# A change to a kernel

A Trainium2 kernel in raw Bass. Each change is traced through the code before it is run; then its result is given, and at the end why.

## The inputs

From the reference program:

~~~python
kernel_name = 'mk_vit_tower_d1_tok_img768_r4_dde462'
~~~

The reference program's inputs, by name, type and shape:

~~~text
x: float32 [2, 3, 64, 64]
L0_tok_ln_gamma: float32 [144]
L0_tok_ln_beta: float32 [144]
L0_tok_W: float32 [144, 192]
L0_tok_b: float32 [192]
L0_attn_W_attn: float32 [192, 576]
L0_attn_b_attn: float32 [576]
L0_attn_W_proj: float32 [192, 192]
L0_attn_b_proj: float32 [192]
L0_ffn_router_w: float32 [192, 4]
L0_ffn_router_b: float32 [4]
L0_ffn_w1: float32 [4, 192, 192]
L0_ffn_b1: float32 [4, 192]
L0_ffn_w2: float32 [4, 192, 192]
L0_ffn_b2: float32 [4, 192]
~~~

## The kernel

This version passes the check below. Parts that the changes do not touch are left out, as marked.

~~~python
import concourse.bass as bass
from concourse import mybir
from contextlib import ExitStack
def vit_tower(nc, x, tok_gamma, tok_beta, tok_w, tok_b, w_attn, b_attn, w_proj, b_proj,
              router_w, router_b, w1, b1, w2, b2, out):
    fp32 = mybir.dt.float32
    fp32r = mybir.dt.float32r
    bf16 = mybir.dt.bfloat16
    ALU = mybir.AluOpType
    ACT = mybir.ActivationFunctionType
    AX = mybir.AxisListType
    P = 128
    B, C, IMG, _ = x.shape
    PATCH = 4
    SHIFT = PATCH // 2
    G = IMG // PATCH
    ROWS = C * PATCH
    KINDS = 3
    FK = ROWS * PATCH
    F = KINDS * FK
    FB = F - P
    D = tok_w.shape[1]
    DB = D - P
    S = G * G
    TPB = S // P
    NT = B * TPB
    TOK = B * S
    H = 12
    HS = D // H
    HG = 4
    NG = H // HG
    UNITS = B * NG
    PAIRS = H // 2
    SLOT = 4 * HS
    NE, HID = router_w.shape[1], w1.shape[2]
    NH = NE * HID
    HC = NH // P
    TOK_EPS = 1e-5
# ... lines 39 to 46 stand in the diff
        def sb(name, shape, dt=fp32):
            return ctx.enter_context(nc.sbuf_tensor(name, shape, dt))
        def sem(name):
            return ctx.enter_context(nc.semaphore(name))
# ... lines 51 to 56 left out
        tokw_b = sb("tokw_b", [P, D])
# ... lines 58 to 75 stand in the diff
        b2_hi = sb("b2_hi", [P, D], fp32r)
        b2_lo = sb("b2_lo", [P, D], fp32r)
        ident = sb("ident", [P, P])
        ident_r = sb("ident_r", [P, P], fp32r)
# ... lines 80 to 86 stand in the diff
        first_wins = sb("first_wins", [P, TPB, NE])
        stats = sb("stats", [P, NT, 6])
# ... lines 89 to 107 stand in the diff
        onehot_t = sb("onehot_t", [P, TOK], fp32r)
        hidden = sb("hidden", [P, B, HC, S])
        skip = sb("skip", [P, NT, D])
        result = sb("result", [P, NT, D])
# ... lines 112 to 135 stand in the diff
            n = BIG.index(what)
            return n % 2, n // 2
        def small_use(what):
            w = 0 if what in SMALL[0] else 1
            return w, SMALL[w].index(what)
# ... lines 141 to 145 left out
        tokw_in, qkvw_in, projw_in, rw_in = sem("tokw_in"), sem("qkvw_in"), sem("projw_in"), sem("rw_in")
        projb_in, h_biased = sem("projb_in"), sem("h_biased")
        w1_in, w2_in, b2_in = sem("w1_in"), sem("w2_in"), sem("b2_in")
        gb_in = sem("gb_in")
        consts = sem("consts")
        idents = sem("idents")
        ones_set = sem("ones_set")
        ftb_full, ftb_done = sem("ftb_full"), sem("ftb_done")
        stats_done, aggr_done = sem("stats_done"), sem("aggr_done")
# ... lines 155 to 158 left out
        xn_done = sem("xn_done")
        ft_done = sem("ft_done")
        hi_done, lo_done = sem("hi_done"), sem("lo_done")
        turn_full = sem("turn_full")
        turned = [sem(f"turned{g}") for g in range(NG)]
        max_split = sem("max_split")
        maxt_done = sem("maxt_done")
# ... lines 166 to 178 stand in the diff
        xhi_done, xagain_done, xlo_done = sem("xhi_done"), sem("xagain_done"), sem("xlo_done")
# ... lines 180 to 185 left out
        big_full = [sem(f"big_full{i}") for i in range(2)]
        small_full = [sem(f"small_full{i}") for i in range(2)]
        h_in, h_out, logit_in, max_done = sem("h_in"), sem("h_out"), sem("logit_in"), sem("max_done")
        warm_set, recip_done, proj_zero = sem("warm_set"), sem("recip_done"), sem("proj_zero")
        block = ctx.enter_context(nc.Block())
        def qk_area(t):
            if t == NT - 1:
                return small[small_use(("qkv", t))[0]][:, 0:2 * D]
            return big[big_use(("qkv", t))[0]][:, 0:2 * D]
        def v_area(t):
# ... lines 196 to 201 stand in the diff
                return small_full[w], n + 1
# ... lines 203 to 209 left out
        def cols(t):
            return slice(P * t, P * t + P)
# ... lines 212 to 215 left out
        def load_chunks(queue, dst, rows, done, blocks=1):
            for c, p0, r0, r1 in ((0, 0, 0, P), (1, 0, P, D), (1, DB, P, D)):
                d = dst[p0:p0 + r1 - r0, c, :]
                if blocks > 1:
                    d = d.rearrange("d (e n) -> d e n", e=blocks)
                queue.dma_start(d, rows(slice(r0, r1))).then_inc(done, 16)
        @block.sync
        def _(sp):
# ... lines 224 to 230 left out
            sp.wait_ge(tokw_zero, 1)
            sp.dma_start(tokw_b[0:FB, :], planes[P // 16:]).then_inc(tokw_in, 16)
            sp.wait_ge(patches_done, 4)
# ... lines 234 to 247 stand in the diff
            sp.dma_start(w2_sb[:], w2.rearrange("e n d -> (e n) d").rearrange("(c p) d -> p c d", p=P))\
                .then_inc(w2_in, 16)
# ... lines 250 to 263 stand in the diff
                sp.wait_ge(result_done, t + 1)
                sp.dma_start(out[t // TPB, cols(t % TPB), :], result[:, t, :]).then_inc(out_done, 16)
            sp.wait_ge(out_done, 16 * NT)
        @block.gpsimd
        def _(pool):
            step = [0]
            def link(ins):
                step[0] += 1
                ins.then_inc(pool_step, 1)
                pool.wait_ge(pool_step, step[0])
# ... lines 274 to 276 left out
            nc.gpsimd.tensor_copy(ident_b[:], ident[:]).then_inc(idents, 1)
            link(nc.gpsimd.memset(minus_half[:], -0.5))
# ... lines 279 to 296 stand in the diff
            link(nc.gpsimd.memset(expert_rows[:], 0.0))
            ev = expert_rows[:].rearrange("e (f n) -> e f n", f=NE)
# ... lines 299 to 301 left out
            def rstds(t0, t1):
                n_rstd[0] += 1
                pool.wait_ge(var_done, n_rstd[0])
                nc.gpsimd.tensor_tensor(rstd[:, t0:t1], var_eps[:, t0:t1], minus_half[:, 0:t1 - t0], ALU.pow).then_inc(rstd_done, 1)
# ... lines 306 to 318 left out
            def bias_added(b):
                pool.wait_ge(projb_in, 16)
                pool.wait_ge(xn_done, NT + TPB * b + TPB)
                s = slice(TPB * b, TPB * b + TPB)
                nc.gpsimd.tensor_tensor(h[:, s, :], h[:, s, :], projb[:].unsqueeze(1).to_broadcast([P, TPB, D]),
# ... lines 324 to 346 stand in the diff
                    skips(n)
        @block.scalar
        def _(act):
# ... lines 350 to 370 left out
            def small_in(what):
                w, n = small_use(what)
                act.wait_ge(small_full[w], n + 1)
                return w
            def tok_turned(t):
# ... lines 376 to 384 stand in the diff
                nc.scalar.activation(xt[DB:, 3, c], xt[DB:, 1, c].bitcast(fp32), ACT.Copy)\
                    .then_inc(xagain_done, t1 - t0)
            def split_high(t):
# ... lines 388 to 393 left out
                nc.scalar.activation(halves[:, t % 2, 0:H, 1:3, :], q.unsqueeze(2).to_broadcast([P, H, 2, HS]),
                                     ACT.Copy).then_inc(hi_done, 1)
                nc.scalar.activation(halves[:, t % 2, H:2 * H, 1:4:2, :],
                                     k.unsqueeze(2).to_broadcast([P, H, 2, HS]), ACT.Copy).then_inc(hi_done, 1)
# ... lines 398 to 404 stand in the diff
                    if g == 0:
# ... lines 406 to 425 left out
            def gelu(n):
                b, c = n // (HC // 2), n % (HC // 2) * 2
                a, _ = big_use(("hidden", b))
                act.wait_ge(hidden_full, n + 1)
# ... lines 430 to 446 stand in the diff
                        act.wait_ge(ffn_rows_zero, 3)
# ... lines 448 to 461 stand in the diff
                    values_in(n)
                if stage == "turn":
                    turned_halves(n)
                if stage == "max_t":
                    max_rows(n)
# ... lines 467 to 477 stand in the diff
        def _(dve):
            step = [0]
            def link(ins):
                step[0] += 1
                ins.then_inc(dve_step, 1)
                dve.wait_ge(dve_step, step[0])
            def small_in(what):
                w, n = small_use(what)
                dve.wait_ge(small_full[w], n + 1)
                return w
            def big_in(what):
                a, n = big_use(what)
                dve.wait_ge(big_full[a], n + 1)
# ... lines 491 to 496 stand in the diff
            dve.wait_ge(idents, 1)
            nc.vector.tensor_copy(ident_r[:], ident[:]).then_inc(idents, 1)
            nc.vector.memset(projw[:], 0.0).then_inc(proj_zero, 1)
# ... lines 500 to 516 left out
            def variances(t0, t1, eps):
                ts = range(t0, t1)
                stats_of[0] += t1 - t0
                dve.wait_ge(stats_done, stats_of[0])
                for t in ts:
                    nc.vector.bn_aggr(mv[:, t, :], stats[:, t, :]).then_inc(aggr_done, 1)
                dve.wait_ge(aggr_done, stats_of[0])
                nc.vector.tensor_scalar(var_eps[:, t0:t1], mv[:, t0:t1, 1], eps, None,
                                        ALU.add).then_inc(var_done, 1)
# ... lines 526 to 529 left out
            def tok_rows(t):
                w, _ = small_use(("tok", t))
                return small[w][:, 0:D]
            def low_halves(lo, w, hi, c):
# ... lines 534 to 545 stand in the diff
                for t in range(t0, t1):
                    nc.vector.tensor_scalar(xn[:, t, 0:width], src(t), mv[:, t, 0:1], rstd[:, t:t + 1],
                                            ALU.subtract, ALU.mult).then_inc(xn_done, 1)
# ... lines 549 to 560 left out
            def maxima(u):
# ... lines 562 to 576 left out
                high, low = (max_parts[:, p, :, :, :, c].rearrange("p i n o -> p i o n") for c in range(2))
                link(nc.vector.tensor_copy(high, whole))
# ... lines 579 to 588 stand in the diff
                s = slice(TPB * b, TPB * b + TPB)
                nc.vector.tensor_tensor(h[:, s, :], small[w][:, 0:TPB * D].rearrange("p (t d) -> p t d", t=TPB),
                                        h[:, s, :], ALU.add).then_inc(h_out, 1)
# ... lines 592 to 594 left out
            def route(b):
# ... lines 596 to 612 left out
            def last_sum(t):
                w = small_in(("y", t))
# ... lines 615 to 624 stand in the diff
                                    ALU.subtract).then_inc(bias_split, 1)
            nc.vector.memset(xt[0:DB, 3, :].bitcast(fp32), 1.0).then_inc(ones_set, 1)
            def tok_turned(t):
                dve.wait_ge(gb_in, 16 * 4)
                dve.wait_ge(ones_set, 1)
# ... lines 630 to 635 stand in the diff
            for t in range(TPB):
                token_stats(t)
# ... lines 638 to 640 left out
            for stage, n in ORDER:
# ... lines 642 to 646 left out
                if stage == "tok" and n < TPB:
                    variances(n, n + 1, EPS)
                if (stage, n) == ("tok", TPB - 1):
# ... lines 650 to 655 stand in the diff
                    dve.wait_ge(h_in, TPB * (n + 1))
# ... lines 657 to 685 stand in the diff
                        low_halves(w1_lo, w1_sb, w1_hi, n).then_inc(weights_lo, 1)
# ... lines 687 to 695 left out
                if stage == "turn":
# ... lines 697 to 703 stand in the diff
                if stage == "route":
# ... lines 705 to 710 left out
        def _(pe):
# ... lines 712 to 723 stand in the diff
            def ready(what):
                w, n = small_use(what)
                if n:
                    pe.wait_ge(*read_by(SMALL[w][n - 1]))
                return w
            def big_ready(what):
                a, n = big_use(what)
                if n:
                    last = BIG[2 * (n - 1) + a]
                    pe.wait_ge(*read_by(last))
                    if last[0] == "qkv":
                        pe.wait_ge(v_done, last[1] + 1)
                    if last[0] == "turn":
                        pe.wait_ge(turned[1], last[1] + 1)
                        pe.wait_ge(turned[2], last[1] + 1)
                return a
            def mm(o, l, r, start=True, stop=True, **k):
                return nc.tensor.matmul(o, l, r, start=start, stop=stop, **k)
# ... lines 742 to 754 stand in the diff
            def rows_out(what, xa, xb, wa, wb, width):
                w = ready(what)
                t = what[1]
# ... lines 758 to 774 stand in the diff
                pe.wait_ge(lo_done, 2 * t + 2)
                pe.wait_ge(hi_done, 2 * t + 2)
                pe.wait_ge(slots_set, 3)
                for g in range(NG):
                    for i in range(4):
                        n = PAIRS * (i // 2) + 2 * g + i % 2
                        last = nc.tensor.transpose(
# ... lines 782 to 821 left out
            def shifted_scores(u):
# ... lines 823 to 828 left out
                for k0, j in ((P, 0), (P, 2), (0, 1), (0, 0), (0, 3), (0, 2), (P, 1), (P, 3)):
# ... lines 830 to 834 left out
                    last = mm(place(j, k0), qk(hd, 1, b, k0, k0 + P), qk(hd, 0, b, k0, S),
                              skip_group_check=True)
                    if (k0, j) == (P, 2):
                        last.then_inc(even_shifted, 1)
                last.then_inc(big_full[a], 1)
# ... lines 840 to 864 stand in the diff
                s = slice(S * b, S * b + S)
# ... lines 866 to 869 left out
            def mask_experts(n):
                b, c0 = n // (HC // 2), n % (HC // 2) * 2
# ... lines 872 to 894 left out
            keep_warm(START)
# ... lines 896 to 904 stand in the diff
                    pe.wait_ge(ftb_done, n + 1)
# ... lines 906 to 919 stand in the diff
                        ready(("v", n))
                    qkv(n, v_area(n), 2 * D, 3 * D).then_inc(v_ready(n)[0], 1)
# ... lines 922 to 928 stand in the diff
# ... lines 929 to 933 left out
                if stage == "proj":
# ... lines 935 to 950 stand in the diff
                            last = mm(o, xt[:, k, cols(TPB * n + i)], rws, start=(j == 0), stop=(j == 4))
                    last.then_inc(small_full[w], 1)
# ... lines 953 to 993 left out
~~~

## The check

Each version is built for the chip and then run in the instruction-level simulator with its race detector on. The run must end, and the outputs must be finite and agree with the reference within bounds. A version can fail by a data race, a semaphore race, a deadlock, NaN or inf, wrong values, a read of memory that it has not written, or a refusal by the build. The simulator fills memory that was never written with NaN and refuses most reads of bytes that still belong to an earlier tile. The race detector takes semaphore waits and drains, with what follows from them, as order. Queue order serves between TensorE's matmuls and transposes, except in the row-tile case below; on another engine it does not order a compute instruction's write after an earlier compute instruction's read, whatever the distance. It also counts as data races, when nothing orders them, two engines on one PSUM bank and 32-partition quadrant, reads included; two matmuls from different row tiles of one tiling mode into one bank and quadrant; and two Pool instructions in which different Q7 cores both read or both write the same 16 partitions, the cores being counted from each operand's start partition. A wait on an engine's compute instruction covers its earlier compute instructions. Most reads of SBUF or PSUM bytes last written under another tensor's name are refused, padding included.

## Change 1, to the kernel above

~~~diff
--- before.py
+++ after.py
@@ -39,8 +39,9 @@
     EPS = 1e-5
     SCALE = float(HS) ** -0.5
     MASKED = -1e30
-    START = 30
-    FILL = {("tok_t", 1): 2, ("tok", 1): 6}
+    START = 34
+    FILL = {("tok_t", 1): 2, ("tok", 1): 5}
+    PREFILL = {("max_t", 0): 3}
     OFF = float(2 ** 30)
     ctx = ExitStack()
     with ctx:
@@ -58,18 +59,16 @@
         gb_a = sb("gb_a", [P, 2])
         gb_b = sb("gb_b", [FB, 2])
         qkvw = sb("qkvw", [P, 2, 3 * D])
-        qkvw_hi = sb("qkvw_hi", [P, 2, 3 * D], fp32r)
-        qkvw_lo = sb("qkvw_lo", [P, 2, 3 * D], fp32r)
         rw = sb("rw", [P, 2, NE])
         rw_hi = sb("rw_hi", [P, 2, NE], fp32r)
         rw_lo = sb("rw_lo", [P, 2, NE], fp32r)
         w1_sb = sb("w1_sb", [P, 2, NH])
         w1_hi = sb("w1_hi", [P, 2, NH], fp32r)
         w1_lo = sb("w1_lo", [P, 2, NH], fp32r)
-        NB1, NB2 = 3 * D // DB, NH // DB
-        bias_in = sb("bias_in", [DB, NB1 + NB2 + 1])
-        bias_parts = sb("bias_parts", [DB, 2, NB1 + NB2 + 1], fp32r)
-        projw = sb("projw", [P, NG, TPB, D])
+        NB = NH // DB
+        bias_in = sb("bias_in", [DB, NB + 1])
+        bias_parts = sb("bias_parts", [DB, 2, NB + 1], fp32r)
+        projw = sb("projw", [P, 2, D])
         projb = sb("projb", [P, D])
         w2_sb = sb("w2_sb", [P, HC, D])
         b2_sb = sb("b2_sb", [NE, D])
@@ -80,7 +79,6 @@
         ident_b = sb("ident_b", [P, P], bf16)
         later = sb("later", [P, P], bf16)
         expert_rows = sb("expert_rows", [NE, NH])
-        ones = sb("ones", [P, TPB + 1, HS])
         warm = sb("warm", [P, 512], bf16)
         first_act = sb("first_act", [P, 1])
         minus_half = sb("minus_half", [P, TPB])
@@ -89,19 +87,23 @@
         mv = sb("mv", [P, NT, 2])
         var_eps = sb("var_eps", [P, NT])
         rstd = sb("rstd", [P, NT])
-        xn = sb("xn", [P, NT, D])
+        xn = sb("xn", [P, NT, 2 * P])
+        xf = sb("xf", [P, 2, TOK])
         xt = sb("xt", [P, 4, TOK], fp32r)
         ft_a = sb("ft_a", [P, TOK])
         ft_b = sb("ft_b", [P, TOK])
         h = sb("h", [P, NT, D])
         halves = sb("halves", [P, 2, 2 * H, 4, HS], fp32r)
         qk_t = sb("qk_t", [P, NG, 4, TOK], fp32r)
-        v_aug = sb("v_aug", [P, NT, 2 * H + 1, HS])
+        v_aug = sb("v_aug", [P, NT, H, 2, HS])
         neg_max = sb("neg_max", [P, 2, TPB, HG])
         max_parts = sb("max_parts", [P, 2, TPB, 2, 2, SLOT], fp32r)
         probs = sb("probs", [P, 2, HG * (S + P)])
-        recip = sb("recip", [P, 2, P])
-        ctx_t = sb("ctx_t", [P, B, NG, P])
+        QB = S // 32
+        ctx_q = sb("ctx_q", [P, 2, QB, 2, HS])
+        recip = sb("recip", [P, 2, QB])
+        ctx_n = sb("ctx_n", [P, 2, QB, 2, HS])
+        ctx_t = sb("ctx_t", [P, B, 2, S])
         best = sb("best", [P, NT])
         tie = sb("tie", [P, NT, NE])
         onehot = sb("onehot", [P, NT, NE])
@@ -112,24 +114,25 @@
         big = [ctx.enter_context(nc.psum_tensor(f"big{i}", [P, 3 * 512], fp32)) for i in range(2)]
         small = [ctx.enter_context(nc.psum_tensor(f"small{i}", [P, 512], fp32)) for i in range(2)]
         ORDER = [(stage, int(n)) for stage, n in (use.split() for use in (
-            "tok_t 0, tok_t 1, tok 0, tok 1, x2_t 0, x2_t 1, qkv 0, tok_t 2, tok_t 3, qkv 1, high 0, low 0,"
-            "tok 2, tok 3, v 0, low 1, weights 0, v 1, xn 1, turn 0, turn 1, x2_t 2, x2_t 3,"
-            "scores 0, high 1, qkv 2, low 2, v 2, max_t 0, scores 1, expo 0, qkv 3, low 3, max_t 1, turn 2,"
-            "scores 2, v 3, pv 0, turn 3, max_t 2, expo 1,"
-            "scores 3, expo 2, pv 1, max_t 3, scores 4, expo 3, pv 2, max_t 4,"
-            "scores 5, expo 4, proj 0, max_t 5, weights 1, norm 0, pv 3, weights 2, expo 5, pv 4, x3_t 0, pv 5,"
-            "route 0, hidden 0, onehot_t 0, proj 1, more 0, mask 0, mask 1, more 1, mask 2,"
+            "tok_t 0, tok_t 1, tok 0, tok 1, x2_t 0, x2_t 1, qkv 0, tok_t 2, qkv 1, low 0, v 0, low 1,"
+            "tok 2, tok 3, turn 0, xn 1, v 1, turn 1, scores 0, x2_t 2, x2_t 3, high 0, qkv 2, low 2, v 2,"
+            "max_t 0, scores 1, expo 0, qkv 3, low 3, max_t 1, turn 2,"
+            "scores 2, v 3, pv 0, turn 3, max_t 2, expo 1, high 1,"
+            "scores 3, expo 2, high 2, pv 1, max_t 3, scores 4, expo 3, pv 2, max_t 4,"
+            "scores 5, expo 4, proj 0, max_t 5, weights 0, norm 0, pv 3, weights 1, x3_t 0, weights 2, expo 5, pv 4,"
+            "route 0, hidden 0, pv 5, onehot_t 0, more 0, proj 1, mask 0, mask 1, more 1, mask 2,"
             "norm 1, y 0, x3_t 1, y 1, route 1, hidden 1, onehot_t 1,"
             "more 2, mask 3, mask 4, more 3, mask 5, y 2, y 3").split(","))]
-        BIG_STAGES = ("qkv", "turn", "scores", "expo", "x3_t", "hidden")
-        SMALL_STAGES = ("tok_t", "tok", "x2_t", "max_t", "pv", "proj", "route", "onehot_t", "y")
-        BIG = [use for use in ORDER if use[0] in BIG_STAGES and use != ("qkv", NT - 1)]
+        BIG_STAGES = ("qkv", "turn", "scores", "expo", "hidden")
+        SMALL_STAGES = ("tok", "x2_t", "max_t", "pv", "proj", "route", "onehot_t", "y")
+        BIG = [use for use in ORDER if (use[0] in BIG_STAGES and use != ("qkv", NT - 1)) or use == ("x3_t", 1)]
         def small_bank(use):
-            if use[0] in ("tok_t", "tok", "x2_t", "y"):
+            if use[0] in ("tok", "x2_t", "y") or use in (("tok_t", 0), ("tok_t", 1)):
                 return use[1] % 2
-            return int(use[0] == "pv" and use[1] not in (NG, UNITS - 1) or
-                       use in (("max_t", UNITS - 1), ("route", 0), ("onehot_t", 0), ("qkv", NT - 1)))
-        SMALL = [[use for use in ORDER if (use[0] in SMALL_STAGES or use in (("qkv", NT - 1), ("v", NT - 1)))
+            return int(use[0] == "pv" and use[1] < NG or
+                       use in (("max_t", UNITS - 1), ("x3_t", 0), ("route", 0), ("onehot_t", 0), ("qkv", NT - 1)))
+        SMALL = [[use for use in ORDER if (use[0] in SMALL_STAGES or use in
+                                           (("tok_t", 0), ("tok_t", 1), ("x3_t", 0), ("qkv", NT - 1), ("v", NT - 1)))
                   and small_bank(use) == w]
                  for w in range(2)]
         def big_use(what):
@@ -166,13 +169,14 @@
         slots_set = sem("slots_set")
         exp_done = sem("exp_done")
         causal_done = sem("causal_done")
-        pv_out = sem("pv_out")
+        pv_read, ctx_scaled, pv_out = sem("pv_read"), sem("ctx_scaled"), sem("pv_out")
         qk_full = sem("qk_full")
         hidden_full = sem("hidden_full")
         v_done = sem("v_done")
-        qkvw_hi_done, qkvw_lo_done = sem("qkvw_hi_done"), sem("qkvw_lo_done")
+        qkvw_zero, xn_tail, xf_done = sem("qkvw_zero"), sem("xn_tail"), sem("xf_done")
+        fta_full = sem("fta_full")
         weights_hi, weights_lo = sem("weights_hi"), sem("weights_lo")
-        bias_loaded, bias_split, bias_rows = sem("bias_loaded"), sem("bias_split"), sem("bias_rows")
+        bias_loaded, bias_split = sem("bias_loaded"), sem("bias_split")
         tokw_zero, rows_zero, ffn_rows_zero = sem("tokw_zero"), sem("rows_zero"), sem("ffn_rows_zero")
         bias_zero, bias_hi, expert_in = sem("bias_zero"), sem("bias_hi"), sem("expert_in")
         expert_set, rw_rows_in = sem("expert_set"), sem("rw_rows_in")
@@ -196,6 +200,23 @@
             if t == NT - 1:
                 return small[small_use(("v", t))[0]][:, 0:D]
             return big[big_use(("qkv", t))[0]][:, 512:512 + D]
+        def x3_area(b):
+            if b == 0:
+                w, _ = small_use(("x3_t", 0))
+                return small[w][:, :].rearrange("p (t n) -> p t n", t=TPB)
+            a, _ = big_use(("x3_t", b))
+            return big[a][:, 0:2 * 512].rearrange("p (t n) -> p t n", t=TPB)[:, :, 0:2 * P]
+        def x3_ready(b):
+            if b == 0:
+                w, n = small_use(("x3_t", 0))
+                return small_full[w], n + 1
+            a, n = big_use(("x3_t", b))
+            return big_full[a], n + 1
+        def xn_count(stage, n):
+            return {("tok_t", 0): 1, ("tok_t", 1): 2, ("x2_t", 0): 3, ("x2_t", 1): 4, ("tok_t", 2): 6,
+                    ("x2_t", 2): 7, ("x2_t", 3): 8}[stage, n]
+        def stats_count(n):
+            return n + (TPB if n < TPB else NT) + 1
         def qk_ready(t):
             if t == NT - 1:
                 w, n = small_use(("qkv", t))
@@ -234,14 +255,14 @@
             for t in (0, 2):
                 regroup(sp, t)
             sp.dma_start(tokw_b[FB:FB + 1, :], tok_b.rearrange("(a n) -> a n", a=1)).then_inc(tokw_in, 16)
-            load_chunks(sp, qkvw, lambda r: w_attn[r], qkvw_in)
+            sp.dma_start(qkvw[:, 0, :], w_attn[0:P]).then_inc(qkvw_in, 16)
+            sp.dma_start(qkvw[0:DB, 1, :], w_attn[P:D]).then_inc(qkvw_in, 16)
+            sp.wait_ge(qkvw_zero, 1)
+            sp.dma_start(qkvw[DB:DB + 1, 1, :], b_attn.rearrange("(a n) -> a n", a=1)).then_inc(qkvw_in, 16)
             w1_v = w1.rearrange("e d n -> d e n")
             load_chunks(sp, w1_sb, lambda r: w1_v[r], w1_in, NE)
             sp.wait_ge(bias_split, 1)
-            sp.wait_ge(rows_zero, 3)
-            for i in range(2):
-                sp.dma_start(qkvw_lo[NE + i:NE + i + 1, 1, :].bitcast(fp32),
-                             bias_parts[:, i, 0:NB1].bitcast(fp32)).then_inc(bias_rows, 16)
+            sp.wait_ge(rows_zero, 2)
             sp.dma_start(projb[:], b_proj.rearrange("(a n) -> a n", a=1).to_broadcast([P, D])).then_inc(projb_in, 16)
             load_chunks(sp, rw, lambda r: router_w[r], rw_in)
             sp.dma_start(b2_sb[:], b2).then_inc(b2_in, 16)
@@ -250,14 +271,14 @@
             sp.wait_ge(proj_zero, 1)
             heads = w_proj.rearrange("(g j d) n -> j d g n", g=NG, j=HG)
             for j in range(HG):
-                for i in range(TPB):
-                    p0 = HS * (TPB * j + i)
-                    sp.dma_start(projw[p0:p0 + HS, :, i, :], heads[j]).then_inc(projw_in, 16)
+                p0 = 2 * HS * j
+                sp.dma_start(projw[p0:p0 + HS, :, :], heads[j][:, 0:NG:2, :]).then_inc(projw_in, 16)
+                sp.dma_start(projw[p0 + HS:p0 + 2 * HS, 0, :], heads[j][:, 1, :]).then_inc(projw_in, 16)
             for i in range(2):
                 sp.dma_start(rw_lo[NE + i:NE + i + 1, 1, :].bitcast(fp32),
-                             bias_parts[0:NE, i, NB1 + NB2:].bitcast(fp32)).then_inc(rw_rows_in, 16)
+                             bias_parts[0:NE, i, NB:].bitcast(fp32)).then_inc(rw_rows_in, 16)
                 sp.dma_start(w1_lo[NE + i:NE + i + 1, 1, :].bitcast(fp32),
-                             bias_parts[:, i, NB1:NB1 + NB2].bitcast(fp32)).then_inc(expert_in, 16)
+                             bias_parts[:, i, 0:NB].bitcast(fp32)).then_inc(expert_in, 16)
             sp.wait_ge(expert_set, 1)
             sp.dma_start(w1_lo[0:NE, 1, :].bitcast(fp32), expert_rows[:]).then_inc(expert_in, 16)
             for t in range(NT):
@@ -279,18 +300,14 @@
             link(nc.gpsimd.memset(later[:], 0.0))
             nc.gpsimd.affine_select(out=later[:], in_=later[:], compare_op=ALU.is_ge, fill=MASKED,
                                     base=0, pattern=[[-1, P]], channel_multiplier=1).then_inc(consts, 1)
-            link(nc.gpsimd.memset(ones[:], 0.0))
-            nc.gpsimd.memset(ones[:, 1, :], 1.0).then_inc(consts, 1)
             for e in range(NE):
                 link(nc.gpsimd.memset(first_wins[:, :, e:e + 1], float(NE - e)))
             nc.gpsimd.memset(bias_in[:], 0.0).then_inc(bias_zero, 1)
             pool.wait_ge(bias_zero, 1)
             with nc.allow_non_contiguous_dma(reason="small vectors"):
-                pool.dma_start(bias_in[:, 0:NB1], b_attn.rearrange("(p c) -> p c", c=NB1)).then_inc(bias_loaded, 16)
-                pool.dma_start(bias_in[:, NB1:NB1 + NB2],
-                               b1.rearrange("e n -> (e n)").rearrange("(p c) -> p c", c=NB2)).then_inc(bias_loaded, 16)
-                pool.dma_start(bias_in[0:NE, NB1 + NB2:], router_b.rearrange("(p c) -> p c", c=1))\
-                    .then_inc(bias_loaded, 16)
+                pool.dma_start(bias_in[:, 0:NB],
+                               b1.rearrange("e n -> (e n)").rearrange("(p c) -> p c", c=NB)).then_inc(bias_loaded, 16)
+                pool.dma_start(bias_in[0:NE, NB:], router_b.rearrange("(p c) -> p c", c=1)).then_inc(bias_loaded, 16)
             pool.wait_ge(patches_done, 4)
             regroup(pool, 3)
             nc.gpsimd.memset(max_parts[:].bitcast(fp32), 0.0).then_inc(consts, 1)
@@ -324,23 +341,22 @@
                                         ALU.add).then_inc(h_biased, 1)
             for t in range(TPB):
                 rstds(t, t + 1)
-            rstds(TPB, NT)
             for stage, n in ORDER:
                 if stage == "expo":
                     causal(n)
                 if stage == "tok" and n < TPB:
                     rstds(n, n + 1)
-                if (stage, n) == ("tok", NT - 1):
+                if (stage, n) in (("tok", TPB - 1), ("tok", NT - 1)):
                     rstds(TPB, NT)
-                if (stage, n) == ("tok_t", 3):
-                    pool.wait_ge(xhi_done, TPB)
+                if (stage, n) == ("x2_t", 1):
+                    pool.wait_ge(xf_done, TPB)
                     plain = halves[:].bitcast(fp32)
                     nc.gpsimd.memset(plain[:, :, 0:H, 0, :], 0.0).then_inc(slots_set, 1)
                     nc.gpsimd.memset(plain[:, :, H:2 * H, 0, 2:HS], 0.0).then_inc(slots_set, 1)
                     nc.gpsimd.memset(plain[:, :, H:2 * H, 0, 0:2], 1.0).then_inc(slots_set, 1)
                     bias_added(0)
                 if (stage, n) == ("scores", 0):
-                    pool.wait_ge(xlo_done, NT)
+                    pool.wait_ge(xf_done, NT)
                     bias_added(1)
                 if stage == "proj":
                     rstds(TPB * n, TPB * n + TPB)
@@ -376,9 +392,15 @@
                 w = small_in(("tok_t", t))
                 nc.scalar.activation(ft_a[:, cols(t)], small[w][:, 0:P], ACT.Identity, bias=gb_a[:, 1:2],
                                      scale=gb_a[:, 0:1]).then_inc(ft_done, 1)
-            def x_high(o, t):
-                nc.scalar.activation(xt[:, 0:2, cols(t)], o.rearrange("p (c q) -> p c q", c=2), ACT.Copy)\
-                    .then_inc(xhi_done, 1)
+            def tok_pair_turned():
+                act.wait_ge(fta_full, 2)
+                nc.scalar.activation(ft_a[:, S:2 * S], big[1][:, P:3 * P], ACT.Identity, bias=gb_a[:, 1:2],
+                                     scale=gb_a[:, 0:1]).then_inc(ft_done, 2)
+            def x_high(b):
+                c = slice(S * b, S * b + S)
+                nc.scalar.activation(xt[:, 0:2, c].rearrange("p c (t q) -> p c t q", t=TPB),
+                                     x3_area(b).rearrange("p t (c q) -> p c t q", c=2), ACT.Copy)\
+                    .then_inc(xhi_done, TPB)
             def x_again(n, t0, t1):
                 act.wait_ge(xhi_done, n)
                 c = slice(P * t0, P * t1)
@@ -398,7 +420,7 @@
             def values_in(t):
                 act.wait_ge(*v_ready(t))
                 v = v_area(t).rearrange("p (n d) -> p n d", n=H)
-                nc.scalar.activation(v_aug[:, t, 1:2 * H:2, :], v, ACT.Copy).then_inc(v_done, 1)
+                nc.scalar.activation(v_aug[:, t, :, 0, :], v, ACT.Copy).then_inc(v_done, 1)
             def turned_halves(t):
                 a, m = big_use(("turn", t))
                 for g in (0, 2):
@@ -430,17 +452,18 @@
                 nc.scalar.activation(hidden[:, b, c:c + 2, :],
                                      big[a][:, S * c:S * (c + 2)].rearrange("p (c q) -> p c q", c=2),
                                      ACT.Gelu).then_inc(hidden_done, 1)
-            def qkvw_high(c):
-                nc.scalar.activation(qkvw_hi[:, c, :], qkvw[:, c, :], ACT.Copy).then_inc(qkvw_hi_done, 1)
             act.wait_ge(gb_in, 16 * 4)
             act.wait_ge(ones_set, 2)
             for stage, n in ORDER:
-                if stage == "tok_t":
+                if stage == "tok_t" and n < TPB:
                     tok_turned(n)
+                if (stage, n) == ("tok_t", TPB):
+                    tok_pair_turned()
                 if stage == "high":
-                    act.wait_ge(w1_in, 16 * 3)
-                    nc.scalar.activation(w1_hi[:, n, :], w1_sb[:, n, :], ACT.Copy).then_inc(weights_hi, 1)
-                    if n == 1:
+                    if n < 2:
+                        act.wait_ge(w1_in, 16 * 3)
+                        nc.scalar.activation(w1_hi[:, n, :], w1_sb[:, n, :], ACT.Copy).then_inc(weights_hi, 1)
+                    else:
                         act.wait_ge(rw_in, 16 * 3)
                         nc.scalar.activation(rw_hi[:], rw[:], ACT.Copy).then_inc(weights_hi, 1)
                         act.wait_ge(b2_in, 16)
@@ -448,14 +471,12 @@
                         nc.scalar.activation(b2_hi[0:NE, :], b2_sb[:], ACT.Copy).then_inc(weights_hi, 1)
                 if stage == "tok":
                     w = small_in(("tok", n))
-                    act.wait_ge(stats_done, NT + n + 1)
+                    act.wait_ge(stats_done, stats_count(n))
                     nc.scalar.activation(h[:, n, :], small[w][:, 0:D], ACT.Copy).then_inc(h_in, 1)
-                    if n < TPB:
-                        act.wait_ge(qkvw_in, 16 * 3)
-                        qkvw_high(n)
                 if stage == "x2_t":
-                    x_high(small[small_in(("x2_t", n))][:, 0:2 * P], n)
-                    x_again(n + 1, n, n + 1)
+                    w = small_in(("x2_t", n))
+                    nc.scalar.activation(xf[:, :, cols(n)], small[w][:, 0:2 * P].rearrange("p (c q) -> p c q", c=2),
+                                         ACT.Copy).then_inc(xf_done, 1)
                 if stage == "qkv":
                     split_high(n)
                 if stage == "v":
@@ -467,11 +488,9 @@
                 if stage == "expo":
                     exps(n)
                 if stage == "x3_t":
-                    a, m = big_use(("x3_t", n))
-                    act.wait_ge(big_full[a], m + 1)
-                    for i in range(TPB):
-                        x_high(big[a][:, 512 * i:512 * i + 2 * P], TPB * n + i)
-                    x_again(NT + TPB * (n + 1), TPB * n, TPB * n + TPB)
+                    act.wait_ge(*x3_ready(n))
+                    x_high(n)
+                    x_again(TPB * (n + 1), TPB * n, TPB * n + TPB)
                 if stage == "mask":
                     gelu(n)
         @block.vector
@@ -491,6 +510,7 @@
                 return a
             nc.vector.memset(warm[:], 0.0).then_inc(warm_set, 1)
             nc.vector.memset(tokw_b[:], 0.0).then_inc(tokw_zero, 1)
+            nc.vector.memset(qkvw[DB:, 1, :], 0.0).then_inc(qkvw_zero, 1)
             nc.vector.memset(first_up[:, :, 0:SHIFT, :], 0.0).then_inc(zero_in, 1)
             nc.vector.memset(patches[:, 0, 2 * FK:3 * FK], 0.0).then_inc(pad_done, 1)
             nc.vector.memset(ft_b[:], 1.0).then_inc(ones_set, 1)
@@ -534,12 +554,15 @@
                 rows = slice(0 if c == 0 else DB, P)
                 return nc.vector.tensor_tensor(lo[rows, c, :], w[rows, c, :], hi[rows, c, :].bitcast(fp32),
                                                ALU.subtract)
-            def x_low(o, n, t):
-                dve.wait_ge(xhi_done, n)
-                nc.vector.tensor_tensor(xt[:, 2, cols(t)], o[:, 0:P], xt[:, 0, cols(t)].bitcast(fp32),
-                                        ALU.subtract).then_inc(xlo_done, 1)
-                nc.vector.tensor_tensor(xt[0:DB, 1, cols(t)], o[DB:, P:2 * P], xt[DB:, 1, cols(t)].bitcast(fp32),
-                                        ALU.subtract).then_inc(xlo_done, 1)
+            def x_low(b):
+                dve.wait_ge(xhi_done, TPB * (b + 1))
+                c = slice(S * b, S * b + S)
+                for rows, src, k, hi in ((slice(0, P), slice(0, P), 2, 0), (slice(0, DB), slice(DB, P), 1, 1)):
+                    nc.vector.tensor_tensor(
+                        xt[rows, k, c].rearrange("p (t q) -> p t q", t=TPB),
+                        x3_area(b)[src, :, P * hi:P * hi + P],
+                        xt[src, hi, c].bitcast(fp32).rearrange("p (t q) -> p t q", t=TPB),
+                        ALU.subtract).then_inc(xlo_done, 1)
             def normalise(src, t0, t1, width):
                 n_rstd[0] += 1
                 dve.wait_ge(rstd_done, n_rstd[0])
@@ -579,10 +602,19 @@
                 nc.vector.tensor_tensor(low, whole, high.bitcast(fp32), ALU.subtract).then_inc(max_split, 1)
             def context(u):
                 w = small_in(("pv", u))
-                nc.vector.reciprocal(recip[:, u % 2, :], small[w][:, P:2 * P]).then_inc(recip_done, 1)
+                p, pair, half = u % 2, u % NG // 2, u % NG % 2
+                nc.vector.transpose(ctx_q[:, p, :, :, :].rearrange("p n o d -> p (n o d)"), small[w][:, 0:S])\
+                    .then_inc(pv_read, 1)
+                dve.wait_ge(pv_read, u + 1)
+                nc.vector.reciprocal(recip[:, p, :], ctx_q[:, p, :, 1, 0]).then_inc(recip_done, 1)
                 dve.wait_ge(recip_done, u + 1)
-                nc.vector.tensor_tensor(ctx_t[:, u // NG, u % NG, :], small[w][:, 0:P], recip[:, u % 2, :],
-                                        ALU.mult).then_inc(pv_out, 1)
+                nc.vector.tensor_tensor(ctx_n[:, pair, :, half, :], ctx_q[:, p, :, 0, :],
+                                        recip[:, p, :].unsqueeze(2).to_broadcast([P, QB, HS]),
+                                        ALU.mult).then_inc(ctx_scaled, 1)
+                if u % NG > 0:
+                    dve.wait_ge(ctx_scaled, u + 1)
+                    nc.vector.transpose(ctx_t[:, u // NG, pair, :],
+                                        ctx_n[:, pair, :, :, :].rearrange("p n o d -> p (n o d)")).then_inc(pv_out, 1)
             def attention_out(b):
                 w = small_in(("proj", b))
                 dve.wait_ge(h_biased, b + 1)
@@ -615,10 +647,12 @@
                 dve.wait_ge(skip_done, t // TPB + 1)
                 nc.vector.tensor_tensor(result[:, t, :], small[w][:, 0:D], skip[:, t, :],
                                         ALU.add).then_inc(result_done, 1)
-            nc.vector.memset(v_aug[:, :, 0:2 * H + 1:2, :], 0.0).then_inc(ones_set, 1)
-            nc.vector.memset(qkvw_lo[0:DB, 1, :].bitcast(fp32), 0.0).then_inc(rows_zero, 1)
+            nc.vector.memset(v_aug[:, :, :, 1, :], 1.0).then_inc(ones_set, 1)
+            link(nc.vector.memset(ctx_n[:, 1, :, 1, :], 0.0))
+            nc.vector.memset(xn[:, :, D:D + 1], 1.0).then_inc(xn_tail, 1)
+            nc.vector.memset(xn[:, :, D + 1:], 0.0).then_inc(xn_tail, 1)
             nc.vector.memset(rw_lo[0:DB, 1, :].bitcast(fp32), 0.0).then_inc(rows_zero, 1)
-            dve.wait_ge(bias_loaded, 16 * 3)
+            dve.wait_ge(bias_loaded, 16 * 2)
             nc.vector.tensor_copy(bias_parts[:, 0, :], bias_in[:]).then_inc(bias_hi, 1)
             dve.wait_ge(bias_hi, 1)
             nc.vector.tensor_tensor(bias_parts[:, 1, :], bias_in[:], bias_parts[:, 0, :].bitcast(fp32),
@@ -630,6 +664,10 @@
                 dve.wait_ge(ftb_full, t + 1)
                 nc.vector.tensor_scalar(ft_b[0:FB, cols(t)], big[1][0:FB, 512 * (t % 2):512 * (t % 2) + P],
                                         gb_b[:, 0:1], gb_b[:, 1:2], ALU.mult, ALU.add).then_inc(ftb_done, 1)
+            def tok_pair_turned():
+                dve.wait_ge(ftb_full, NT)
+                nc.vector.tensor_scalar(ft_b[0:FB, S:2 * S], big[1][0:FB, 512 + P:512 + 3 * P],
+                                        gb_b[:, 0:1], gb_b[:, 1:2], ALU.mult, ALU.add).then_inc(ftb_done, 2)
             def token_stats(t):
                 dve.wait_ge(tokens_in[t], 16)
                 nc.vector.bn_stats(stats[:, t, :], tokens[:, t, :]).then_inc(stats_done, 1)
@@ -650,6 +688,10 @@
                     for t in range(TPB):
                         dve.wait_ge(h_in, t + 1)
                         normalise(tok_rows, t, t + 1, D)
+                    for t in range(TPB, NT):
+                        token_stats(t)
+                    variances(TPB, NT, TOK_EPS)
+                    normalise(token_rows, TPB, NT, F)
                 if (stage, n) == ("tok", NT - 1):
                     variances(TPB, NT, EPS)
                 if stage == "xn":
@@ -657,29 +699,14 @@
                     normalise(h_rows, TPB * n, TPB * n + TPB, D)
                 if stage == "proj":
                     variances(TPB * n, TPB * n + TPB, EPS)
-                if stage == "tok_t":
+                if stage == "tok_t" and n < TPB:
                     tok_turned(n)
-                if (stage, n) == ("tok_t", 1):
-                    for t in range(TPB, NT):
-                        token_stats(t)
-                    variances(TPB, NT, TOK_EPS)
-                if (stage, n) == ("tok", 0):
-                    normalise(token_rows, TPB, NT, F)
+                if (stage, n) == ("tok_t", TPB):
+                    tok_pair_turned()
                 if stage == "norm":
                     normalise(h_rows, TPB * n, TPB * n + TPB, D)
-                if stage == "x2_t":
-                    w, _ = small_use(("x2_t", n))
-                    x_low(small[w], n + 1, n)
-                if (stage, n) == ("tok", 1):
-                    dve.wait_ge(qkvw_hi_done, 1)
-                    low_halves(qkvw_lo, qkvw, qkvw_hi, 0).then_inc(qkvw_lo_done, 1)
-                if (stage, n) == ("x2_t", 1):
-                    dve.wait_ge(qkvw_hi_done, 2)
-                    low_halves(qkvw_lo, qkvw, qkvw_hi, 1).then_inc(qkvw_lo_done, 1)
                 if stage == "x3_t":
-                    a, _ = big_use(("x3_t", n))
-                    for i in range(TPB):
-                        x_low(big[a][:, 512 * i:512 * i + 2 * P], NT + TPB * n + i + 1, TPB * n + i)
+                    x_low(n)
                 if stage == "weights":
                     if n < 2:
                         dve.wait_ge(weights_hi, n + 1)
@@ -697,7 +724,7 @@
                     turned_halves(n)
                 if stage == "scores":
                     if n == 0:
-                        dve.wait_ge(consts, 3)
+                        dve.wait_ge(consts, 2)
                     maxima(n)
                 if stage == "pv":
                     context(n)
@@ -712,12 +739,12 @@
             def read_by(what):
                 stage, n = what
                 return {
-                    "tok_t": (ft_done, n + 1), "tok": (h_in, n + 1), "x2_t": (xlo_done, 2 * n + 2),
+                    "tok_t": (ft_done, n + 1), "tok": (h_in, n + 1), "x2_t": (xf_done, n + 1),
                     "qkv": (lo_done, 2 * n + 2), "turn": (turned[0], n + 1),
                     "scores": (max_done, 2 * n + 2), "max_t": (maxt_done, 2 * n + 2),
-                    "expo": (exp_done, n + 1), "pv": (pv_out, n + 1),
+                    "expo": (exp_done, n + 1), "pv": (pv_read, n + 1),
                     "proj": (h_out, n + 1),
-                    "x3_t": (xlo_done, 2 * NT + 2 * TPB * (n + 1)), "route": (logit_in, n + 1),
+                    "x3_t": (xlo_done, 2 * (n + 1)), "route": (logit_in, n + 1),
                     "onehot_t": (onehott_done, 2 * n + 2), "hidden": (hidden_done, HC // 2 * (n + 1)),
                     "y": (result_done, n + 1), "v": (v_done, n + 1),
                 }[stage]
@@ -742,13 +769,18 @@
             def turn_tokens(t):
                 w = ready(("tok_t", t))
                 nc.tensor.transpose(small[w][:, 0:P], xn[:, t, 0:P], ident[:]).then_inc(small_full[w], 1)
-                if t >= 2:
-                    pe.wait_ge(ftb_done, t - 1)
                 nc.tensor.transpose(big[1][0:FB, 512 * (t % 2):512 * (t % 2) + P], xn[:, t, P:F], ident[:])\
                     .then_inc(ftb_full, 1)
-            def turn_rows(o, t):
+            def turn_token_pair():
+                pe.wait_ge(ftb_done, TPB)
+                for t in range(TPB, NT):
+                    o = P * (t - 1)
+                    nc.tensor.transpose(big[1][:, o:o + P], xn[:, t, 0:P], ident[:]).then_inc(fta_full, 1)
+                    nc.tensor.transpose(big[1][0:FB, 512 + o:512 + o + P], xn[:, t, P:F], ident[:])\
+                        .then_inc(ftb_full, 1)
+            def turn_rows(o, t, c):
                 nc.tensor.transpose(o[:, 0:P], xn[:, t, 0:P], ident[:])
-                return nc.tensor.transpose(o[:, P:2 * P], xn[:, t, D - P:D], ident[:])
+                return nc.tensor.transpose(o[:, P:2 * P], xn[:, t, c:c + P], ident[:])
             def products(c0, c1, w_hi, w_lo):
                 return [(k, w[:, c, c0:c1]) for k, c, w in
                         ((0, 0, w_hi), (0, 0, w_lo), (2, 0, w_hi), (1, 1, w_hi), (3, 1, w_lo))]
@@ -758,17 +790,8 @@
                 mm(small[w][:, 0:width], xa[:, cols(t)], wa, stop=False)
                 mm(small[w][:, 0:width], xb[:, cols(t)], wb, start=False).then_inc(small_full[w], 1)
             def qkv(t, o, c0, c1):
-                for n, (k, w) in enumerate(products(c0, c1, qkvw_hi, qkvw_lo)):
-                    if t == 0 and n == 1:
-                        pe.wait_ge(qkvw_lo_done, 1)
-                    if n == 2:
-                        pe.wait_ge(xlo_done, 2 * t + 2)
-                    if t == 0 and n == 4:
-                        pe.wait_ge(qkvw_lo_done, 2)
-                        pe.wait_ge(bias_rows, 16 * 2)
-                    if n == 4:
-                        pe.wait_ge(xagain_done, t + 1)
-                    last = mm(o, xt[:, k, cols(t)], w, start=(n == 0), stop=(n == 4))
+                for c in range(2):
+                    last = mm(o, xf[:, c, cols(t)], qkvw[:, c, c0:c1], start=(c == 0), stop=(c == 1))
                 return last
             def turn_halves(t):
                 a = big_ready(("turn", t))
@@ -840,25 +863,22 @@
             def values(u):
                 w = ready(("pv", u))
                 b, g = u // NG, u % NG
-                for of_ones in (0, 1):
-                    for k, i in ((0, 0), (0, 1), (1, 1)):
-                        if not of_ones:
-                            pe.wait_ge(causal_done, 2 * u + k + 1)
-                        for j in range(HG):
-                            n = 2 * (j % 2) + j // 2
-                            c = S * n + P * i if k == 0 else HG * S + P * n
-                            v = ones[:, 1 - i:3 - i, :] if of_ones else \
-                                v_aug[:, TPB * b + k, 2 * (HG * g + j) + 1 - i:2 * (HG * g + j) + 3 - i, :]
-                            last = mm(small[w][32 * j:32 * j + 32, P * of_ones:P * of_ones + P],
-                                      v.rearrange("p s d -> p (s d)"), probs[:, u % 2, c:c + P],
-                                      start=(i == 0), stop=(k == 1), skip_group_check=True)
+                for k in range(TPB):
+                    pe.wait_ge(causal_done, 2 * u + k + 1)
+                    for j in range(HG):
+                        n = 2 * (j % 2) + j // 2
+                        c = S * n if k == 0 else HG * S + P * n
+                        last = mm(small[w][32 * j:32 * j + 32, P * k:S],
+                                  v_aug[:, TPB * b + k, HG * g + j, :, :].rearrange("p s d -> p (s d)"),
+                                  probs[:, u % 2, c:c + S - P * k], start=(k == 0), stop=(k == 1), skip_group_check=True)
                 last.then_inc(small_full[w], 1)
             def project(b):
                 w = ready(("proj", b))
-                pe.wait_ge(pv_out, NG * (b + 1))
-                for g in range(NG):
-                    last = mm(small[w][:, 0:TPB * D], ctx_t[:, b, g, :],
-                              projw[:, g, :, :].rearrange("p i n -> p (i n)"), start=(g == 0), stop=(g == NG - 1))
+                pe.wait_ge(pv_out, 2 * (b + 1))
+                for t in range(TPB):
+                    for pair in range(2):
+                        last = mm(small[w][:, D * t:D * t + D], ctx_t[:, b, pair, cols(t)], projw[:, pair, :],
+                                  start=(pair == 0), stop=(pair == 1))
                 last.then_inc(small_full[w], 1)
             def hidden_in(b, chunks):
                 a, _ = big_use(("hidden", b))
@@ -896,9 +916,16 @@
             pe.wait_ge(idents, 2)
             pe.wait_ge(ones_set, 2)
             for stage, n in ORDER:
+                if (stage, n) in PREFILL:
+                    w = ready((stage, n))
+                    for i in range(PREFILL[stage, n]):
+                        mm(small[w][:, :], warm[:, 0:P], warm[:])
                 if stage == "tok_t":
-                    pe.wait_ge(xn_done, n + 1)
-                    turn_tokens(n)
+                    pe.wait_ge(xn_done, xn_count(stage, n))
+                    if n < TPB:
+                        turn_tokens(n)
+                    else:
+                        turn_token_pair()
                 if stage == "tok":
                     pe.wait_ge(tokw_in, 16 * 3)
                     pe.wait_ge(ft_done, n + 1)
@@ -906,14 +933,16 @@
                     rows_out(("tok", n), ft_a, ft_b, tokw_a[:], tokw_b[:], D)
                 if stage == "x2_t":
                     w = ready(("x2_t", n))
-                    pe.wait_ge(xn_done, NT + n + 1)
-                    turn_rows(small[w], n).then_inc(small_full[w], 1)
+                    pe.wait_ge(xn_tail, 2)
+                    pe.wait_ge(xn_done, xn_count(stage, n))
+                    turn_rows(small[w], n, P).then_inc(small_full[w], 1)
                 if stage == "qkv":
-                    pe.wait_ge(qkvw_hi_done, 2)
+                    pe.wait_ge(qkvw_in, 16 * 3)
                     (ready if n == NT - 1 else big_ready)(("qkv", n))
                     if n == 1:
                         pe.wait_ge(ftb_done, NT)
-                    pe.wait_ge(xhi_done, n + 1)
+                        pe.wait_ge(ft_done, NT)
+                    pe.wait_ge(xf_done, n + 1)
                     qkv(n, qk_area(n), 0, 2 * D).then_inc(qk_ready(n)[0], 1)
                 if stage == "v":
                     if n == NT - 1:
@@ -922,7 +951,7 @@
                 if stage == "turn":
                     turn_halves(n)
                 if stage == "scores":
-                    pe.wait_ge(consts, 3)
+                    pe.wait_ge(consts, 2)
                     pe.wait_ge(ones_set, 3)
                     scores(n)
                 if stage == "max_t":
@@ -935,16 +964,20 @@
                     pe.wait_ge(projw_in, 16 * TPB * HG)
                     project(n)
                 if stage == "x3_t":
-                    a = big_ready(("x3_t", n))
+                    if n == 0:
+                        ready(("x3_t", n))
+                    else:
+                        big_ready(("x3_t", n))
                     pe.wait_ge(xn_done, 2 * NT + TPB * (n + 1))
-                    turn_rows(big[a], TPB * n)
-                    turn_rows(big[a][:, 512:], TPB * n + 1).then_inc(big_full[a], 1)
+                    for i in range(TPB):
+                        last = turn_rows(x3_area(n)[:, i, :], TPB * n + i, D - P)
+                    last.then_inc(x3_ready(n)[0], 1)
                 if stage == "route":
                     w = ready(("route", n))
                     pe.wait_ge(weights_lo, 4)
                     pe.wait_ge(rw_rows_in, 16 * 2)
-                    pe.wait_ge(xlo_done, 2 * NT + 2 * TPB * (n + 1))
-                    pe.wait_ge(xagain_done, NT + TPB * (n + 1))
+                    pe.wait_ge(xlo_done, 2 * (n + 1))
+                    pe.wait_ge(xagain_done, TPB * (n + 1))
                     for i in range(TPB):
                         o = small[w][:, NE * i:NE * i + NE]
                         for j, (k, rws) in enumerate(products(0, NE, rw_hi, rw_lo)):
~~~

### Trace

1. Hunks in order.
 - START/FILL/PREFILL: filler matmul counts; PREFILL targets the `max_t 0` bank.
 - SBUF: `qkvw_hi/lo` and `ones` removed; `projw`, `v_aug`, `xn`, `ctx_t`, `bias_in` reshaped; `xf`, `ctx_q`, `ctx_n` new.
 - ORDER, BIG, SMALL: new schedule; `tok_t 2` and `x3_t 0` change banks.
 - Semaphores: `pv_read`, `ctx_scaled`, `qkvw_zero`, `xn_tail`, `xf_done`, `fta_full` added; helpers `x3_area`, `x3_ready`, `xn_count`, `stats_count`.
 - SP, Pool: bias goes into row DB of `qkvw`; `projw` loads; `consts` falls to 2; `rstds` moved.
 - ACT: pair turn, `x_high` per image, `xf` copies.
 - DVE: pair turn, batched `x_low`, transposing `context`, new memsets.
 - PE: pair transposes, fp32 `qkv`, new `values` and `project`, x3 banks.

2. Sizes that fit the code: D=192, DB=64, HS=16, NG=3, S=256, TPB=2, NT=4, F=144, QB=8. Removals (9216 bytes of `qkvw` halves, 3072 of `projw`) outweigh `xf` (4096), `ctx_q` and `ctx_n` (2048 each), `xn` (+1024) and `ctx_t` (+1024). Space shrinks.

3. Do the `xn_done` counts match DVE order? Initial tokens give 1, 2. At `("tok", 1)` the loop normalises rows 0, 1 (3, 4), then `normalise(token_rows, TPB, NT, F)` gives 5, 6; `xn 1` gives 7, 8. `xn_count` says 3, 4 for x2_t 0/1, 6 for tok_t 2, 7/8 for x2_t 2/3. The `2 * NT + TPB * (n + 1)` waits give 10 and 12 for the norms. Equal.

4. `stats_count`: tokens 1, 2; tok 0/1 are 3, 4; tokens 2/3 are 5, 6; tok 2/3 are 7, 8. The function returns 3, 4, 7, 8. Equal. Pool's `rstds` sequence (0)(1)(0)(1)(2:4)(2:4) then proj 0/1 meets `variances` in the same sequence, and `normalise` waits 1 to 8 likewise. Does the second `bn_aggr` into `mv[:, 2:4]` follow the token normalise's reads? It waits for `stats_done` 8 from a later DVE instruction, which covers the earlier ones.

5. Pair turn. t=2 gives o=128, t=3 gives o=256: `big[1]` bank 0 columns 128–383 for ft_a, bank 1 columns 640–895 for ft_b. PE first waits `ftb_done` 2, so DVE has left both banks. ACT waits `fta_full` 2; after that increment PE writes only bank 1. DVE waits `ftb_full` 4, after every transpose. ACT reads bank 0 and DVE bank 1: no conflict. `qkv 1`, first BIG use of big[1], waits `ftb_done` 4 and `ft_done` 4 (ACT increments by 2 onto 2). Overwriting the token rows of `xn` at `xn 1` follows DVE's own `ftb_full` 4 wait.

6. Bias row in qkv. `qkvw[DB:, 1, :]` is zeroed, SP waits `qkvw_zero`, then writes row 64; PE waits `qkvw_in` 48 for three DMAs. Chunk 1 of `xf` is `xn` columns 128–255: features, a one at 192, zeros from 193, set under `xn_tail` 2, which PE awaits. `normalise` writes at most 192 columns, so the tail survives. All 128 rows are defined, and both operands are fp32.

7. x2_t banks: ACT alone reads them now, and `read_by` is `xf_done`. DVE's tok normalise reads the same small bank after `h_in`; x2_t's `xn_done` wait (3 or 4) covers that read before the overwrite. For tok 2/3 ACT's `stats_done` wait puts the DVE read before `h_in`.

8. Is `values` correct on written bits? k=0 starts on columns 0–255 of each quadrant, k=1 accumulates on 128–255. As the Trainium skill's PSUM page says, the start clears bits per bank and written quadrant; the four j's sit in four quadrants, so no group clears another. The stationary block is 16 value columns and 16 ones. The second probs block is c=HG*S+P*n, width 128, as before.

9. `context`. The Vector page says its transpose works on independent 32×32 blocks. Partition 32j+i then holds query 32n+i, columns 0–15 values and 16 the sum; reciprocal and product fit `[P, 8, 16]`. Transposed back, row 32j+16·half+d matches `projw` rows p0 (g=0,2) and p0+16 (g=1). The unused half of pair 1 is zeroed with `link`. `projw_in` gets 4·2 DMAs, 128, as awaited.

10. Reuse in `context`: u=2 rewrites `ctx_q[0]`; u=1 waited `ctx_scaled` 2, covering u=0's read. u=3 rewrites `ctx_q[1]` after u=2 waited 3. u=3 rewrites `ctx_n` pair 0, read by u=1's transpose; u=2's `pv_read` wait is on a later DVE instruction and covers it. u=5 on pair 1 is covered by the `pv_read` waits of u=3 onward. `pv_out` reaches 2 then 4, as `project` asks. PSUM is read only by the first transpose, so release on `pv_read` is safe.

11. `project`: t=1's start clears bits over columns 0–191, already finished; data stay. Fine.

12. x3: image 0 takes one small bank as 2×256, image 1 two big banks. `x_high` rearranges both sides to p c t q. `x_low` waits `xhi_done` 2 or 4, writing rows 0–63 of chunk 1 while `x_again` reads rows 64 up. Route waits `xlo_done` 2(n+1), `xagain_done` 2(n+1); both are counted so.

13. Constants: `consts` lost the one `ones` increment, 3 to 2. `rows_zero` lost `qkvw_lo`, 3 to 2. `bias_loaded` has two DMAs. `ones_set` still totals 3. `weights_hi` still reaches 4 (high 0, high 1, two in high 2).

14. Deadlock walk. Bank 1 ends x2_t 3, qkv 3, pv 0–2, max_t 5, x3_t 0, route 0, onehot_t 0, y 1, y 3. Bank 0 ends proj 0, pv 3–5, proj 1, y 0, route 1. Each `ready` names a reader whose stage is earlier in ORDER. turn 1 needs `v_done` 2, and v 1 precedes it. Pool's `xf_done` 4 at scores 0 needs x2_t 3, which needs the rstds of tok 3, earlier on Pool. PREFILL calls `ready` (xf_done 3) before it writes; max_t 0 follows on PE.

15. `exps`, which reuses `probs`, is largely left out; which semaphore it awaits cannot be read, and `pv_out` now counts differently. No printed line shows a fault there.

16. Forecast: no printed line fails. The riskiest new access is the reuse of `ctx_n` by u=3, closed by `dve.wait_ge(pv_read, u + 1)`. The remaining doubt is the unprinted waits.

Verdict before the run: it passes the check (chance of passing: 83 in 100).

### Result

The version passed the check. It also gave the right result on a Trainium2 chip.

## Why change 1 passed

A near version failed with a data race:

~~~text
PsumBankConflict: PSUM bank conflict (core 0): DVE READ(small1) and the earlier Activation READ(small1) both use PSUM bank 7, partitions 0-31, and nothing orders them: the earlier instruction is Activation instruction #66 and engine DVE is only synchronized with Activation instructions through #65.
Prior Instruction I-310 : ACT Activation out=[dt.float32r@xt_set+128:[[2048, 128], [512, 2], [1, 128]]] in=[dt.float32@small1_set+256:[[512, 128], [1, 256]], 0, 1, 0] func=ActivationFunctionType.Copy  update:S[xhi_done]++1
[cut]
~~~

From that version to this one (the hunks that bear on the fault; 3 others are left out):

~~~diff
--- before.py
+++ after.py
@@ -204,7 +204,7 @@
             if b == 0:
                 w, _ = small_use(("x3_t", 0))
-                return [small[w][:, 2 * P * i:2 * P * i + 2 * P] for i in range(TPB)]
+                return small[w][:, :].rearrange("p (t n) -> p t n", t=TPB)
             a, _ = big_use(("x3_t", b))
-            return [big[a][:, 512 * i:512 * i + 2 * P] for i in range(TPB)]
+            return big[a][:, 0:2 * 512].rearrange("p (t n) -> p t n", t=TPB)[:, :, 0:2 * P]
         def x3_ready(b):
             if b == 0:
@@ -397,7 +397,9 @@
                 nc.scalar.activation(ft_a[:, S:2 * S], big[1][:, P:3 * P], ACT.Identity, bias=gb_a[:, 1:2],
                                      scale=gb_a[:, 0:1]).then_inc(ft_done, 2)
-            def x_high(o, t):
-                nc.scalar.activation(xt[:, 0:2, cols(t)], o.rearrange("p (c q) -> p c q", c=2), ACT.Copy)\
-                    .then_inc(xhi_done, 1)
+            def x_high(b):
+                c = slice(S * b, S * b + S)
+                nc.scalar.activation(xt[:, 0:2, c].rearrange("p c (t q) -> p c t q", t=TPB),
+                                     x3_area(b).rearrange("p t (c q) -> p c t q", c=2), ACT.Copy)\
+                    .then_inc(xhi_done, TPB)
             def x_again(n, t0, t1):
                 act.wait_ge(xhi_done, n)
@@ -488,6 +490,5 @@
                 if stage == "x3_t":
                     act.wait_ge(*x3_ready(n))
-                    for i, o in enumerate(x3_area(n)):
-                        x_high(o, TPB * n + i)
+                    x_high(n)
                     x_again(TPB * (n + 1), TPB * n, TPB * n + TPB)
                 if stage == "mask":
@@ -554,10 +555,13 @@
                 return nc.vector.tensor_tensor(lo[rows, c, :], w[rows, c, :], hi[rows, c, :].bitcast(fp32),
                                                ALU.subtract)
-            def x_low(o, n, t):
-                dve.wait_ge(xhi_done, n)
-                nc.vector.tensor_tensor(xt[:, 2, cols(t)], o[:, 0:P], xt[:, 0, cols(t)].bitcast(fp32),
-                                        ALU.subtract).then_inc(xlo_done, 1)
-                nc.vector.tensor_tensor(xt[0:DB, 1, cols(t)], o[DB:, P:2 * P], xt[DB:, 1, cols(t)].bitcast(fp32),
-                                        ALU.subtract).then_inc(xlo_done, 1)
+            def x_low(b):
+                dve.wait_ge(xhi_done, TPB * (b + 1))
+                c = slice(S * b, S * b + S)
+                for rows, src, k, hi in ((slice(0, P), slice(0, P), 2, 0), (slice(0, DB), slice(DB, P), 1, 1)):
+                    nc.vector.tensor_tensor(
+                        xt[rows, k, c].rearrange("p (t q) -> p t q", t=TPB),
+                        x3_area(b)[src, :, P * hi:P * hi + P],
+                        xt[src, hi, c].bitcast(fp32).rearrange("p (t q) -> p t q", t=TPB),
+                        ALU.subtract).then_inc(xlo_done, 1)
             def normalise(src, t0, t1, width):
                 n_rstd[0] += 1
@@ -703,6 +707,5 @@
                     normalise(h_rows, TPB * n, TPB * n + TPB, D)
                 if stage == "x3_t":
-                    for i, o in enumerate(x3_area(n)):
-                        x_low(o, TPB * n + i + 1, TPB * n + i)
+                    x_low(n)
                 if stage == "weights":
                     if n < 2:
~~~

The weak place is `x3_t 0`. Image 0's two turned tiles now share one small bank: `small[w][:, :].rearrange("p (t n) -> p t n", t=TPB)` is 2×256 fp32, a whole 2 KiB bank. ACT and DVE both read it.

In the near version ACT ran one `x_high` per tile, each adding 1 to `xhi_done`, and `x_low` waited for `i + 1`. After the first ACT read, DVE could start on columns 0–255 while ACT read columns 256–511. The message shows this: the ACT instruction reads `small1_set+256` into `xt_set+128`, and DVE is synchronised only through #65. The DVE instruction is not printed; it is likely the first `x_low` subtraction of tile 0.

Here one activation reads both tiles and does `.then_inc(xhi_done, TPB)`. DVE waits at `dve.wait_ge(xhi_done, TPB * (b + 1))`, so no ACT read of the bank remains. `x_again` reads only `xt`.

The deciding rule, in the message and on the Trainium skill's PSUM page, is that two engines on one bank and quadrant collide, reads and disjoint columns included. The kernel before the change used the same per-tile waits, but its tiles stood at `512 * i`, in separate banks. The near version on a chip: not run.

The trace in hindsight. The forecast was right. Step 12 decided it for the risky place: it put image 0 in one bank as 2×256 and read the DVE wait as `xhi_done` 2 or 4. It did not test the two reads as a bank conflict, and step 16 named `ctx_n` reuse as the riskiest access instead.

Step 14 is false in "Bank 0 ends proj 0, pv 3–5, proj 1, y 0, route 1": by `small_bank` and `ORDER`, `onehot_t 1` and `y 2` follow `route 1`. The other recounted numbers agree with the code.

Step 15 rested on the left-out lines of `exps`; the clean check settles that doubt for the simulator, and the correct chip run is consistent with it.

To carry over. When a change packs outputs that had a PSUM bank each into one shared bank, check that a per-tile semaphore count does not let a second engine read one tile while the first engine still reads the other.
